# A change to a kernel

A Trainium2 kernel in raw Bass. Each change is traced through the code before it is run; then its result is given, and at the end why.

## The inputs

The reference program's inputs, by name, type and shape:

~~~text
x: float32 [32, 128, 128]
ctx_2048: float32 [32, 128, 256]
itok_Bx1_68_817: int32 [32, 1]
g_xattn: float32 [1]
g_ffn: float32 [1]
L0_xattn_b: float32 [128]
L0_ffn_wi: float32 [512, 128]
L0_ffn_bi: float32 [512]
L0_ffn_wo: float32 [128, 512]
L0_ffn_bo: float32 [128]
L0_ffn_lora_A: float32 [8, 16, 128]
L0_ffn_lora_B: float32 [8, 512, 16]
L0_ffn_gate_w: float32 [8, 128]
L0_ffn_gate_b: float32 [8]
~~~

## The kernel

This version passes the check below. Parts that the changes do not touch are left out, as marked.

~~~python
from contextlib import ExitStack
import concourse.bass as bass
from concourse import mybir
ALU = mybir.AluOpType
ACT = mybir.ActivationFunctionType
AX = mybir.AxisListType
F32 = mybir.dt.float32
BF16 = mybir.dt.bfloat16
I32 = mybir.dt.int32
MASK = -1.0e12
EPS = 1.0e-5
QPART = [0, 0, 1, 1, 0, 2]
KPART = [0, 1, 0, 1, 2, 0]
TERM_STEP = 15
BIAS_ROW = 120
MAX_ROW = 125
PARTS = 3
def flamingo(nc, x, ctx, seq_len, g_xattn, g_ffn, b, wi, bi, wo, bo, lora_a, lora_b, gate_w, gate_b, out):
    B, S, D = x.shape
    H = 16
    DH = D // H
    F = wi.shape[0]
    E, R, _ = lora_a.shape
    FC = F // 128
    PAIRS = B // 2
    QUADS = B // 4
    SLOTS = 3
    CH = 4
    G = 4
    GT = 4
    GROUPS = B // GT
    UW = E * R + E
    STACK_DMAS = 11
    es = ExitStack()
    with es:
        def sb(name, shape, dt):
            return es.enter_context(nc.sbuf_tensor(name, shape, dt))
        def psum(name, shape, dt):
            return es.enter_context(nc.psum_tensor(name, shape, dt))
        def sem(name):
            return es.enter_context(nc.semaphore(name))
        X = sb("X", [128, B, D], F32)
        V = sb("V", [128, B, D], F32)
        ident = sb("ident", [128, 128], F32)
        identb = sb("identb", [128, 128], BF16)
        onesf = sb("onesf", [128, 128], F32)
        onesb = sb("onesb", [128, 512], BF16)
        zeros = sb("zeros", [128, 1], F32)
        half_neg = sb("half_neg", [128, B], F32)
        seq_row = sb("seq_row", [128, B], I32)
        qscale = sb("qscale", [128, B], F32)
        gates = sb("gates", [128, 2], F32)
        tanh_g = sb("tanh_g", [128, 2], F32)
        seq_col = sb("seq_col", [B, 1], I32)
        seq_colf = sb("seq_colf", [B, 1], F32)
        key_id = sb("key_id", [B, S], F32)
        b_rows = sb("b_rows", [B, S], F32)
        mask_rows = sb("mask_rows", [B, S], F32)
        bias_rows = sb("bias_rows", [B, S], F32)
        bias_rest = sb("bias_rest", [B, S], F32)
        bias_part = sb("bias_part", [B, PARTS, S], BF16)
# ... lines 62 to 72 left out
        rest = sb("rest", [128, 512], F32)
        part = [sb(f"part{i}", [128, 2, 2, 512], BF16) for i in range(PARTS)]
# ... lines 75 to 80 left out
        vpad = sb("vpad", [128, 2, CH * 137], F32)
# ... lines 82 to 121 left out
        o_acc, qk_t, o_t = bank[4:7]
        bank_out = bank_max[:, :].bitcast(F32)
        s_x = [sem(f"s_x{i}") for i in range(QUADS)]
        s_v = [sem(f"s_v{i}") for i in range(QUADS)]
        s_k = [sem(f"s_k{i}") for i in range(2)]
        s_small = sem("s_small")
        s_w = sem("s_w")
        s_pool_const = sem("s_pool_const")
        s_dve_const = sem("s_dve_const")
        s_bias = sem("s_bias")
        s_line = sem("s_line")
        s_zero = [sem(f"s_zero{i}") for i in range(SLOTS)]
        s_fixed = [sem(f"s_fixed{i}") for i in range(SLOTS)]
        s_tanh = sem("s_tanh")
# ... lines 136 to 140 left out
        s_scale = sem("s_scale")
# ... lines 142 to 145 left out
        s_t1 = sem("s_t1")
        s_full = sem("s_full")
        s_rest = sem("s_rest")
        s_t2 = sem("s_t2")
        s_t3 = sem("s_t3")
# ... lines 151 to 159 left out
        s_vpad = sem("s_vpad")
# ... lines 161 to 179 left out
        s_o = sem("s_o")
        s_fin = sem("s_fin")
        s_out = [sem("s_out0"), sem("s_out1")]
        BATCHES = [(0, 4), (4, 8), (8, B)]
        NNORM = 5
        NMS = 4
        NST2 = 10
        NGATE = 21
        NFIN = 2 * GT
        POOL_CONSTS = 11
        words = stack[:, :, :, :].bitcast(F32)
        def reuse(slot, row, rows):
            return words[:, slot, row:row + rows, :]
# ... lines 193 to 199 left out
        res = reuse(0, 1, 2).rearrange("p s (t d) -> p s t d", t=GT)
        def pair_cols(t, p):
            return t[:, (p // 2) % 2, :, 256 * (p % 2):256 * (p % 2) + 256]
        def halves(t):
            return t[:, :].rearrange("p (s c) -> p s c", s=2)
        def v_window(n, c, g):
            at = (c * G + g) * 32
            return vpad[:, n % 2, at:at + 32]
        def v_column(c):
            return (DH + 1) * c if c < CH - 1 else 0
        def chunk_bank(i):
            return bank[i % 3]
        def bank_cols(t):
            return t[:, :].rearrange("p (j k) -> p j k", j=G)
        block = es.enter_context(nc.Block())
        @block.sync
        def _(sp):
            ctx_t = ctx.rearrange("b s d -> s b d")
            x_t = x.rearrange("b s d -> s b d")
            def load_k(Q):
                if Q >= 2:
                    sp.wait_ge(s_kperm, 2 * (Q - 1))
                sp.dma_start(kin[:, Q % 2, :, :], ctx_t[:, 4 * Q:4 * Q + 4, 0:D]).then_inc(s_k[Q % 2], 16)
            def load_x(Q):
                sp.dma_start(X[:, 4 * Q:4 * Q + 4, :], x_t[:, 4 * Q:4 * Q + 4, :]).then_inc(s_x[Q], 16)
            def load_v(Q):
                sp.dma_start(V[:, 4 * Q:4 * Q + 4, :], ctx_t[:, 4 * Q:4 * Q + 4, D:2 * D]).then_inc(s_v[Q], 16)
            def rows_of_ones(s):
                sp.wait_ge(s_zero[s], 2)
                sp.dma_start(stack[BIAS_ROW:BIAS_ROW + PARTS, s, :, 0:512],
                             onesb[0:PARTS, None, :].to_broadcast([PARTS, H, 512])).then_inc(s_fixed[s], 16)
                sp.dma_start(stack[MAX_ROW:MAX_ROW + PARTS, s, :, 512:1024],
                             onesb[0:PARTS, None, :].to_broadcast([PARTS, H, 512])).then_inc(s_fixed[s], 16)
            def rows(s, r, lo, hi):
                return stack[r:r + TERM_STEP * (DH - 1) + 1:TERM_STEP, s, :, lo:hi]
            def bias_to_stack(Q):
                if Q >= SLOTS:
                    sp.wait_ge(s_sc2, 4 * CH * (Q - SLOTS + 1))
                sp.dma_start(stack[BIAS_ROW:BIAS_ROW + PARTS, Q % SLOTS, :, 512:1024],
                             bias_line[:, None, 512 * Q:512 * Q + 512].to_broadcast([PARTS, H, 512])
                             ).then_inc(s_stack[Q % SLOTS], 16)
            def part_to_stack(Q, i):
                s, t = Q % SLOTS, Q % 2
                sp.wait_ge((s_t1, s_t2, s_t3)[i], 2 * (Q + 1))
                for r in range(len(QPART)):
                    if QPART[r] == i and KPART[r] == i:
                        sp.dma_start(rows(s, r, 0, 1024),
                                     part[i][:, t, :, :].rearrange("p s c -> p (s c)")).then_inc(s_stack[s], 16)
                    elif QPART[r] == i:
                        sp.dma_start(rows(s, r, 0, 512), part[i][:, t, 0, :]).then_inc(s_stack[s], 16)
                    elif KPART[r] == i:
                        sp.dma_start(rows(s, r, 512, 1024), part[i][:, t, 1, :]).then_inc(s_stack[s], 16)
            def max_to_stack(p):
                sp.wait_ge(s_mTc, p + 1)
                c0 = 256 * (p % 2)
                sp.dma_start(stack[MAX_ROW:MAX_ROW + PARTS, (p // 2) % SLOTS, :, c0:c0 + 256],
                             max_rows[:, p % 2, :]).then_inc(s_maxrow[p % 4], 16)
            def load_weights():
# ... lines 258 to 264 left out
                with nc.allow_non_contiguous_dma(reason="512 biases to columns, once"):
                    sp.dma_start(bi_col[:, :], bi.rearrange("(c p) -> p c", p=128)).then_inc(s_w, 16)
                sp.dma_start(bo_rows[:, :], bo.rearrange("(o k) -> o k", o=1).to_broadcast([128, D])).then_inc(s_w, 16)
                sp.dma_start(gb_rows[:, :], gate_b.rearrange("(o k) -> o k", o=1).to_broadcast([128, E])).then_inc(s_w, 16)
            load_x(0)
            load_k(0)
            load_x(1)
            load_k(1)
            for Q in range(2, QUADS):
                load_x(Q)
            sp.wait_ge(s_bias, 6)
            for i in range(PARTS):
                sp.dma_start(bias_line[i:i + 1, :].rearrange("p (b k) -> p b k", b=B),
                             bias_part[:, i, :]).then_inc(s_line, 16)
            sp.wait_ge(s_pool_const, 4)
            rows_of_ones(0)
            sp.wait_ge(s_line, 16 * PARTS)
            bias_to_stack(0)
            for i in range(PARTS):
                part_to_stack(0, i)
            load_v(0)
            load_k(2)
            rows_of_ones(1)
            for q in range(PAIRS + 1):
                Q = q // 2 + 1
                if q == 1:
                    rows_of_ones(2)
                if q % 2 == 1 and Q < QUADS:
                    part_to_stack(Q, 1)
                    part_to_stack(Q, 2)
                if q % 2 == 0 and Q < QUADS:
                    bias_to_stack(Q)
                if q >= 1:
                    max_to_stack(q - 1)
                if q % 2 == 0 and Q < QUADS:
                    part_to_stack(Q, 0)
                    if Q + 2 < QUADS:
                        load_k(Q + 2)
# ... lines 303 to 310 left out
            sp.wait_ge(s_out[1], 16 * (GROUPS // 2))
        @block.gpsimd
        def _(pool):
            pool.memset(ident[:, :], 0.0).then_inc(s_pool_const, 1)
            pool.memset(identb[:, :], 0.0).then_inc(s_pool_const, 1)
            pool.memset(onesf[:, :], 1.0).then_inc(s_pool_const, 1)
            pool.memset(onesb[:, :], 1.0).then_inc(s_pool_const, 1)
            pool.wait_ge(s_pool_const, 2)
            for m in (ident, identb):
                pool.affine_select(out=m[:, :], in_=m[:, :], compare_op=ALU.not_equal, fill=1.0, base=0,
                                   pattern=[[-1, 128]], channel_multiplier=1).then_inc(s_pool_const, 1)
            pool.memset(half_neg[:, :], -0.5).then_inc(s_pool_const, 1)
            pool.iota(key_id[:, :], pattern=[[1, S]], base=0, channel_multiplier=0,
                      allow_small_or_imprecise_dtypes=True).then_inc(s_pool_const, 1)
            pool.memset(zeros[:, :], 0.0).then_inc(s_pool_const, 1)
            pool.iota(first[:, :], pattern=[[-1, E]], base=E, channel_multiplier=0,
                      allow_small_or_imprecise_dtypes=True).then_inc(s_pool_const, 1)
            pool.memset(vpad[:, :, :], 0.0).then_inc(s_pool_const, 1)
            pool.wait_ge(s_pool_const, POOL_CONSTS)
            for s in range(2):
                for c in range(CH):
                    for g in range(G):
                        at = (c * G + g) * 32 + v_column(c) + DH
                        last = pool.memset(vpad[:, s, at:at + 1], 1.0)
                    last.then_inc(s_vpad, 1)
            def perm(t):
                return t.rearrange("p b (h d) -> p b d h", h=H)
            def rsqrt(k):
                lo, hi = BATCHES[k]
                pool.wait_ge(s_var, k + 1)
                pool.tensor_tensor(rstd[:, lo:hi], veps[:, lo:hi], half_neg[:, lo:hi], ALU.pow).then_inc(s_pow, 1)
            def permute_k(p):
                pool.wait_ge(s_k[(p // 2) % 2], 16 * (p // 4 + 1))
                if p >= 2:
                    pool.wait_ge(s_qkT, p - 1)
                pool.tensor_copy(kperm[:, p % 2, :, :].rearrange("p b (d h) -> p b d h", h=H),
                                 perm(kin[:, (p // 2) % 2, 2 * (p % 2):2 * (p % 2) + 2, :])).then_inc(s_kperm, 1)
            def normalise(p):
                pool.wait_ge(s_scale, 2 * (min(p // 2, len(BATCHES) - 1) + 1))
                if p >= 2:
                    pool.wait_ge(s_qkT, p - 1)
                for i in range(2):
                    pool.tensor_scalar(xhat[:, p % 2, i, :].rearrange("p (d h) -> p d h", h=H),
                                       X[:, 2 * p + i, :].rearrange("p (h d) -> p d h", h=H),
                                       qmul[:, 2 * p + i:2 * p + i + 1], qadd[:, 2 * p + i:2 * p + i + 1],
                                       ALU.mult, ALU.add).then_inc(s_xhat, 1)
            def place_v(n):
                if n % 4 == 0:
                    pool.wait_ge(s_v[n // 4], 16)
                if n >= 2:
                    pool.wait_ge(s_pv, CH * (n - 1))
                else:
                    pool.wait_ge(s_vpad, 2 * CH)
                v = V[:, n, :].rearrange("p (c g d) -> p c g d", c=CH, g=G)
                dst = vpad[:, n % 2, :].rearrange("p (c w) -> p c w", c=CH)[:, 0:CH - 1, 0:128]
                pool.tensor_copy(dst.rearrange("p c (g w) -> p c g w", g=G)[:, :, :, 0:DH],
                                 v[:, 0:CH - 1, :, :]).then_inc(s_vpad, 1)
                dst = vpad[:, n % 2, 128 * (CH - 1):128 * CH].rearrange("p (g w) -> p g w", g=G)
                pool.tensor_copy(dst[:, :, 0:DH], v[:, CH - 1, :, :]).then_inc(s_vpad, 1)
            def first_rest(p):
                pool.wait_ge(s_full, p + 1)
                if p >= 1:
                    pool.wait_ge(s_t2, p)
                    pool.wait_ge(s_t3, p)
                pool.tensor_tensor(halves(rest), halves(full), pair_cols(part[0], p), ALU.subtract).then_inc(s_rest, 1)
            def third_part(p):
                pool.wait_ge(s_t2, p + 1)
                pool.tensor_tensor(pair_cols(part[2], p), halves(rest), pair_cols(part[1], p),
                                   ALU.subtract).then_inc(s_t3, 1)
            for q in range(-4, PAIRS + 3):
                if 0 <= q + 4 < PAIRS:
                    if q in (-4, -2, -1):
                        rsqrt((-4, -2, -1).index(q))
                    permute_k(q + 4)
                if 0 <= 2 * q - 3 < B:
                    place_v(2 * q - 3)
                if 0 <= q + 4 < PAIRS:
                    normalise(q + 4)
                if 0 <= q + 3 < PAIRS:
                    first_rest(q + 3)
                if 0 <= 2 * q - 2 < B:
                    place_v(2 * q - 2)
                if 0 <= q + 3 < PAIRS:
                    third_part(q + 3)
            for g in range(GROUPS):
                pool.wait_ge(s_stat2, NST2 * g + 9)
                pool.tensor_tensor(rstd2[:, :], veps2[:, :], half_neg[:, 0:GT], ALU.pow).then_inc(s_pow2, 1)
        @block.scalar
        def _(act):
            act.dma_start(seq_row[:, :], seq_len.rearrange("b o -> o b").to_broadcast([128, B])).then_inc(s_small, 16)
            act.dma_start(seq_col[:, :], seq_len).then_inc(s_small, 16)
            act.dma_start(b_rows[:, :], b.rearrange("(o k) -> o k", o=1).to_broadcast([B, S])).then_inc(s_small, 16)
            act.dma_start(gates[:, 0:1], g_xattn.rearrange("(o k) -> o k", o=1).to_broadcast([128, 1])).then_inc(s_small, 16)
            act.dma_start(gates[:, 1:2], g_ffn.rearrange("(o k) -> o k", o=1).to_broadcast([128, 1])).then_inc(s_small, 16)
            act.wait_ge(s_small, 80)
            act.activation(tanh_g[:, :], gates[:, :], ACT.Tanh).then_inc(s_tanh, 1)
            def zero_half(s):
                half = words[:, s, H // 2:H, :]
                act.activation(half, zeros[:, 0:1, None].to_broadcast([128, H // 2, 512]), ACT.Copy).then_inc(s_zero[s], 1)
            def copy_weights(i):
                dst = (wiT, woT, bT)[i][:, :, :].rearrange("p c f -> p (c f)") if i < 3 else agT[:, :]
                act.wait_ge(s_wT, i + 1)
                act.activation(dst, qk_t[:, 0:dst.shape[1]], ACT.Copy).then_inc(s_wTc, 1)
            def first_part(p):
                act.wait_ge(s_qkT, p + 1)
                if p >= 4:
                    old = p // 2 - 2
                    act.wait_ge(s_stack[old % SLOTS], 16 * STACK_DMAS * (old // SLOTS + 1))
                act.activation(pair_cols(part[0], p), halves(qk_t), ACT.Copy).then_inc(s_t1, 1)
            def float_copy(p):
                if p >= 1:
                    act.wait_ge(s_rest, p)
                act.activation(full[:, :], qk_t[:, :], ACT.Copy).then_inc(s_full, 1)
            def second_part(p):
                act.wait_ge(s_rest, p + 1)
                act.activation(pair_cols(part[1], p), halves(rest), ACT.Copy).then_inc(s_t2, 1)
            def exps(n, c):
                i = CH * n + c
# ... lines 429 to 432 left out
            def copy_o(n):
                act.wait_ge(s_pv, CH * (n + 1))
                if n >= 2:
                    act.wait_ge(s_oT, n - 1)
                act.activation(o_rows[:, n % 2, :], o_acc[:, 0:256], ACT.Copy).then_inc(s_oc, 1)
            def copy_max(p):
                act.wait_ge(s_mT, p + 1)
                if p >= 2:
                    act.wait_ge(s_maxrow[(p - 2) % 4], 16 * ((p - 2) // 4 + 1))
                act.activation(max_rows[:, p % 2, :], bank_max[0:PARTS * H, 0:256], ACT.Copy).then_inc(s_mTc, 1)
            act.wait_ge(s_pool_const, POOL_CONSTS)
            zero_half(0)
            for q in range(-3, PAIRS + 3):
                for i in range(2):
                    n = 2 * (q - 2) + i
                    for c in range(CH):
                        if 0 <= n < B:
                            exps(n, c)
                        if c == 1 and 0 <= n - 1 < B:
                            copy_o(n - 1)
                        if i == 0:
                            if c == 2 and 0 <= q + 3 < PAIRS:
                                first_part(q + 3)
                            if c == 3 and 0 <= q + 3 < PAIRS:
                                float_copy(q + 3)
                            if c == 3 and 0 <= q - (PAIRS - 3) < 4:
                                copy_weights(q - (PAIRS - 3))
                        else:
                            if c == 0 and 0 <= q - 1 < PAIRS:
                                copy_max(q - 1)
                            if c == 2 and 0 <= q + 3 < PAIRS:
                                second_part(q + 3)
                if q in (-2, -1):
                    zero_half(q + 3)
            def normalise(g):
                act.wait_ge(s_stat2, NST2 * (g + 1))
                act.wait_ge(s_pow2, g + 1)
                if g >= 1:
                    act.wait_ge(s_xT, g)
                for t in range(GT):
                    act.activation(xhat2[:, t, :], X[:, GT * g + t, :], ACT.Identity, bias=nmean2[:, t:t + 1],
                                   scale=rstd2[:, t:t + 1]).then_inc(s_xh2, 1)
            def copy_xT(g):
                act.wait_ge(s_xT, g + 1)
                if g >= 2:
                    act.wait_ge(s_d, FC * (g - 1))
                act.activation(xT[:, g % 2, :], qk_t[:, :], ACT.Copy).then_inc(s_xTc, 1)
            def gate_exp(g):
                act.wait_ge(s_gate, NGATE * g + 4)
                act.activation(lexp[:, :, :], lsh[:, :, :], ACT.Exp).then_inc(s_gexp, 1)
# ... lines 483 to 511 left out
        def _(pe):
            pe.wait_ge(s_pool_const, 6)
            def transpose_weights(k):
                if k == 0:
                    pe.wait_ge(s_w, 16 * 11)
                    pe.wait_ge(s_full, PAIRS)
                else:
                    pe.wait_ge(s_wTc, k)
                if k == 3:
                    pe.transpose(qk_t[:, 0:128], a_in[:, :], ident[:, :])
                    mm = pe.transpose(qk_t[:, 128:UW], gw_in[:, :], ident[0:E, 0:E])
                elif k == 4:
                    pe.wait_ge(s_shift, 2)
                    for c in range(FC):
                        mm = pe.matmul(qk_t[:, 0:D], bi_wide[:, c, :], woT[:, c, :], start=(c == 0), stop=(c == FC - 1))
                else:
                    for c in range(FC):
                        src = (wi_in[:, c, :], wo_in[:, c * 128:(c + 1) * 128],
                               b_in[:, c, :, :].rearrange("p e r -> p (e r)"))[k]
                        mm = pe.transpose(qk_t[:, c * 128:(c + 1) * 128], src, ident[:, :])
                mm.then_inc(s_wT, 1)
            def transpose_k(p):
                pe.wait_ge(s_kperm, p + 1)
                if p >= 1:
                    pe.wait_ge(s_full, p)
                for i in range(2):
                    pe.transpose(qk_t[:, 256 + i * 128:256 + (i + 1) * 128], kperm[:, p % 2, i, :], ident[:, :])
            def transpose_q(p):
                pe.wait_ge(s_xhat, 2 * (p + 1))
                for i in range(2):
                    mm = pe.transpose(qk_t[:, i * 128:(i + 1) * 128], xhat[:, p % 2, i, :], ident[:, :])
                mm.then_inc(s_qkT, 1)
            def pass1(n, c):
                i, Q, s = CH * n + c, n // 4, (n // 4) % SLOTS
                if c == 0 and n % 4 == 0:
                    pe.wait_ge(s_stack[s], 16 * STACK_DMAS * (Q // SLOTS + 1))
                    if Q < SLOTS:
                        pe.wait_ge(s_fixed[s], 32)
# ... lines 550 to 557 left out
            def transpose_max(p):
                pe.wait_ge(s_msplit, NMS * (p + 1))
                if p >= 1:
                    pe.wait_ge(s_mTc, p)
                for i in range(2):
                    mm = pe.transpose(bank_max[0:PARTS * H, i * 128:(i + 1) * 128],
                                      max_part[:, p % 2, i, :, :].rearrange("p t h -> p (t h)"), identb[:, :])
                mm.then_inc(s_mT, 1)
# ... lines 566 to 577 left out
            def weigh_v(n, c):
                i = CH * n + c
                if c == 0:
                    pe.wait_ge(s_vpad, 2 * CH + 2 * (n + 1))
                    if n >= 1:
                        pe.wait_ge(s_oc, n)
# ... lines 584 to 594 left out
                for i in range(2):
                    mm = pe.transpose(o_t[:, i * 128:(i + 1) * 128], o_rows[:, n % 2, i * 128:(i + 1) * 128], ident[:, :])
                mm.then_inc(s_oT, 1)
            for q in range(-3, PAIRS + 3):
                for i in range(2):
                    m, n = 2 * q + i, 2 * (q - 2) + i
                    for c in range(CH):
# ... lines 602 to 605 left out
                        if i == 0:
                            if c == 1 and 0 <= q - 1 < PAIRS:
                                transpose_max(q - 1)
                            if c == 0 and 0 <= q + 3 < PAIRS:
                                transpose_k(q + 3)
                            if c == 2 and 0 <= q + 3 < PAIRS:
                                transpose_q(q + 3)
                            if c == 2 and 0 <= q - (PAIRS - 3) < 5:
                                transpose_weights(q - (PAIRS - 3))
# ... lines 615 to 659 left out
            def out_weights(g):
                pe.wait_ge(s_hs, FC * (g + 1))
                if g >= 1:
                    pe.wait_ge(s_fin, NFIN * g)
                for t in range(GT):
                    for c in range(FC):
                        mm = pe.matmul(bank_out[:, t * 128:(t + 1) * 128], hsum[:, c, t * 128:(t + 1) * 128], woT[:, c, :],
                                       start=(c == 0), stop=(c == FC - 1))
                mm.then_inc(s_o, 1)
# ... lines 669 to 688 left out
                    out_weights(g)
        @block.vector
        def _(dve):
            def zero_half(s):
                dve.memset(words[:, s, 0:H // 2, :], 0.0).then_inc(s_zero[s], 1)
            zero_half(0)
            dve.wait_ge(s_small, 80)
            dve.tensor_scalar(qscale[:, :], seq_row[:, :], 0.0, float(DH) ** -0.5, ALU.is_gt,
                              ALU.mult).then_inc(s_dve_const, 1)
            dve.tensor_copy(seq_colf[:, :], seq_col[:, :]).then_inc(s_bias, 1)
            dve.wait_ge(s_pool_const, 8)
            dve.wait_ge(s_bias, 1)
            dve.tensor_scalar(mask_rows[:, :], key_id[:, :], seq_colf[:, 0:1], MASK, ALU.is_ge,
                              ALU.mult).then_inc(s_bias, 1)
            dve.wait_ge(s_bias, 2)
            dve.tensor_tensor(bias_rows[:, :], mask_rows[:, :], b_rows[:, :], ALU.add).then_inc(s_bias, 1)
            dve.wait_ge(s_bias, 3)
            dve.tensor_copy(bias_part[:, 0, :], bias_rows[:, :]).then_inc(s_bias, 1)
            dve.wait_ge(s_bias, 4)
            dve.tensor_tensor(bias_rest[:, :], bias_rows[:, :], bias_part[:, 0, :], ALU.subtract).then_inc(s_bias, 1)
            dve.wait_ge(s_bias, 5)
            dve.tensor_copy(bias_part[:, 1, :], bias_rest[:, :]).then_inc(s_dve_const, 1)
            dve.wait_ge(s_dve_const, 2)
            dve.tensor_tensor(bias_part[:, 2, :], bias_rest[:, :], bias_part[:, 1, :], ALU.subtract).then_inc(s_bias, 1)
            def stats1(Q):
                dve.wait_ge(s_x[Q], 16)
                for n in range(4 * Q, 4 * Q + 4):
                    dve.bn_stats(stats[:, n, :], X[:, n, :]).then_inc(s_stat, 1)
                for k in range(4):
                    dve.wait_ge(s_stat, 8 * Q + k + 1)
                    dve.bn_aggr(mv[:, 4 * Q + k, :], stats[:, 4 * Q + k, :]).then_inc(s_stat, 1)
            def variances1(k):
                lo, hi = BATCHES[k]
                dve.wait_ge(s_stat, 2 * hi)
                dve.tensor_scalar(veps[:, lo:hi], mv[:, lo:hi, 1], EPS, None, ALU.add).then_inc(s_var, 1)
            def scales1(k):
                lo, hi = BATCHES[k]
                dve.wait_ge(s_pow, k + 1)
                dve.wait_ge(s_dve_const, 1)
                dve.tensor_tensor(qmul[:, lo:hi], rstd[:, lo:hi], qscale[:, lo:hi], ALU.mult).then_inc(s_scale, 1)
                dve.wait_ge(s_scale, 2 * k + 1)
                dve.scalar_tensor_tensor(out=qadd[:, lo:hi], in0=mv[:, lo:hi, 0], scalar=-1.0, in1=qmul[:, lo:hi],
                                         op0=ALU.mult, op1=ALU.mult).then_inc(s_scale, 1)
            stats1(0)
            variances1(0)
            stats1(1)
            scales1(0)
            variances1(1)
            zero_half(1)
            scales1(1)
            for Q in range(2, QUADS):
                stats1(Q)
            variances1(2)
            zero_half(2)
            scales1(2)
            def row_max(n, c):
                i, p = CH * n + c, n // 2
                dve.wait_ge(s_sc1, i + 1)
                dve.tensor_reduce(negmax[:, p % 2, n % 2, c * G:(c + 1) * G], bank_cols(sc1[i % 2]), AX.X, ALU.max,
                                  negate=True).then_inc(s_max, 1)
            def split_max(p, step):
                o = NMS * p
                src = negmax[:, p % 2, :, :]
                dst = max_part[:, p % 2, :, :, :]
                if step == 0:
                    dve.wait_ge(s_max, 2 * CH * (p + 1))
                    if p >= 2:
                        dve.wait_ge(s_mT, p - 1)
                    dve.tensor_copy(dst[:, :, 0, :], src).then_inc(s_msplit, 1)
                elif step == 1:
                    dve.wait_ge(s_msplit, o + 1)
                    dve.tensor_tensor(max_rest[:, :, :], src, dst[:, :, 0, :], ALU.subtract).then_inc(s_msplit, 1)
                elif step == 2:
                    dve.wait_ge(s_msplit, o + 2)
                    dve.tensor_copy(dst[:, :, 1, :], max_rest[:, :, :]).then_inc(s_msplit, 1)
                else:
                    dve.wait_ge(s_msplit, o + 3)
                    dve.tensor_tensor(dst[:, :, 2, :], max_rest[:, :, :], dst[:, :, 1, :],
                                      ALU.subtract).then_inc(s_msplit, 1)
            def add_attention(n, step):
                o = NNORM * n
                C3 = CH - 1
                a = o_t[:, 0:128].rearrange("p (g w) -> p g w", g=G)
                z = o_t[:, 128:256].rearrange("p (g w) -> p g w", g=G)
                sums = a[:, :, 0:9 * C3].rearrange("p g (c w) -> p c g w", c=C3)
                rs = rsum[:, n % 2, :, :]
                on = o_norm[:, n % 2, :, :, :]
                if step == 0:
                    dve.wait_ge(s_oT, n + 1)
                    dve.reciprocal(rs[:, 0:C3, :], sums[:, :, :, DH]).then_inc(s_norm, 1)
                elif step == 1:
                    dve.reciprocal(rs[:, C3, :], z[:, :, DH]).then_inc(s_norm, 1)
                elif step == 2:
                    dve.wait_ge(s_norm, o + 2)
                    dve.tensor_tensor(on[:, 0:C3, :, :], sums[:, :, :, 0:DH],
                                      rs[:, 0:C3, :, None].to_broadcast([128, C3, G, DH]), ALU.mult).then_inc(s_norm, 1)
                    dve.tensor_tensor(on[:, C3, :, :], z[:, :, 0:DH],
                                      rs[:, C3, :, None].to_broadcast([128, G, DH]), ALU.mult).then_inc(s_norm, 1)
                else:
                    if n == 0:
                        dve.wait_ge(s_tanh, 1)
                    dve.wait_ge(s_norm, o + 4)
                    dve.scalar_tensor_tensor(out=X[:, n, :], in0=on.rearrange("p c g d -> p (c g d)"),
                                             scalar=tanh_g[:, 0:1], in1=X[:, n, :], op0=ALU.mult,
                                             op1=ALU.add).then_inc(s_norm, 1)
            for q in range(PAIRS + 3):
                for i in range(2):
# ... lines 796 to 813 left out
                                add_attention(o, c + 1)
                        if i == 1 and c == 3 and 0 <= q < PAIRS:
                            split_max(q, 0)
                    if q == PAIRS - 3 and i == 1:
                        dve.wait_ge(s_w, 16 * 11)
                        dve.tensor_scalar(nbi_col[:, :], bi_col[:, :], -1.0, None, ALU.mult).then_inc(s_shift, 1)
                        dve.tensor_copy(bi_wide[:, :, :],
                                        bi_col[:, :, None].to_broadcast([128, FC, 128])).then_inc(s_shift, 1)
            dve.wait_ge(s_wT, 5)
            dve.scalar_tensor_tensor(out=shift[:, :], in0=bo_rows[:, :], scalar=2.0, in1=qk_t[:, 0:D],
                                     op0=ALU.mult, op1=ALU.add).then_inc(s_shift, 1)
            def stats2_of(g):
                o = NST2 * g
# ... lines 827 to 833 left out
                dve.wait_ge(s_stat2, o + 8)
                dve.tensor_scalar(veps2[:, :], mv2[:, :, 1], EPS, None, ALU.add).then_inc(s_stat2, 1)
            def shifts2(g):
                dve.wait_ge(s_pow2, g + 1)
                dve.scalar_tensor_tensor(out=nmean2[:, :], in0=mv2[:, :, 0], scalar=-1.0, in1=rstd2[:, :],
                                         op0=ALU.mult, op1=ALU.mult).then_inc(s_stat2, 1)
            def wide(t):
                return t[:, :, None].to_broadcast([128, GT, E])
# ... lines 842 to 845 left out
            def last_step():
                dve.wait_ge(s_gate, steps[0])
# ... lines 848 to 937 left out
_INS = ["x", "ctx_2048", "itok_Bx1_68_817", "g_xattn", "g_ffn", "L0_xattn_b", "L0_ffn_wi", "L0_ffn_bi", "L0_ffn_wo",
        "L0_ffn_bo", "L0_ffn_lora_A", "L0_ffn_lora_B", "L0_ffn_gate_w", "L0_ffn_gate_b"]
def kernel(**inputs):
# ... lines 941 to 946 left out
    for name in _INS:
        a = _np.ascontiguousarray(inputs[name])
        arrays[f"in_{name}_dram"] = a
        args.append(nc.dram_tensor(f"in_{name}_dram", a.shape, _mybir.dt.from_np(a.dtype), kind="ExternalInput").ap())
    shape = inputs["x"].shape
    args.append(nc.dram_tensor("out_0_dram", shape, _mybir.dt.float32, kind="ExternalOutput").ap())
# ... lines 953 to 956 left out
~~~

## The check

Each version is built for the chip and then run in the instruction-level simulator with its race detector on. The run must end, and the outputs must be finite and agree with the reference within bounds. A version can fail by a data race, a semaphore race, a deadlock, NaN or inf, wrong values, a read of memory that it has not written, or a refusal by the build. The simulator fills memory that was never written with NaN and refuses most reads of bytes that still belong to an earlier tile.

## Change 1, to the kernel above

~~~diff
--- before.py
+++ after.py
@@ -43,7 +43,6 @@
         V = sb("V", [128, B, D], F32)
         ident = sb("ident", [128, 128], F32)
         identb = sb("identb", [128, 128], BF16)
-        onesf = sb("onesf", [128, 128], F32)
         onesb = sb("onesb", [128, 512], BF16)
         zeros = sb("zeros", [128, 1], F32)
         half_neg = sb("half_neg", [128, B], F32)
@@ -124,7 +123,9 @@
         s_x = [sem(f"s_x{i}") for i in range(QUADS)]
         s_v = [sem(f"s_v{i}") for i in range(QUADS)]
         s_k = [sem(f"s_k{i}") for i in range(2)]
-        s_small = sem("s_small")
+        s_seq = sem("s_seq")
+        s_b = sem("s_b")
+        s_gates = sem("s_gates")
         s_w = sem("s_w")
         s_pool_const = sem("s_pool_const")
         s_dve_const = sem("s_dve_const")
@@ -180,13 +181,14 @@
         s_o = sem("s_o")
         s_fin = sem("s_fin")
         s_out = [sem("s_out0"), sem("s_out1")]
-        BATCHES = [(0, 4), (4, 8), (8, B)]
+        LEAD = 4
+        BATCHES = [(0, 4), (4, 8), (8, 16), (16, B)]
         NNORM = 5
         NMS = 4
         NST2 = 10
         NGATE = 21
         NFIN = 2 * GT
-        POOL_CONSTS = 11
+        POOL_CONSTS = 10
         words = stack[:, :, :, :].bitcast(F32)
         def reuse(slot, row, rows):
             return words[:, slot, row:row + rows, :]
@@ -225,7 +227,7 @@
             def load_v(Q):
                 sp.dma_start(V[:, 4 * Q:4 * Q + 4, :], ctx_t[:, 4 * Q:4 * Q + 4, D:2 * D]).then_inc(s_v[Q], 16)
             def rows_of_ones(s):
-                sp.wait_ge(s_zero[s], 2)
+                sp.wait_ge(s_zero[s], 4)
                 sp.dma_start(stack[BIAS_ROW:BIAS_ROW + PARTS, s, :, 0:512],
                              onesb[0:PARTS, None, :].to_broadcast([PARTS, H, 512])).then_inc(s_fixed[s], 16)
                 sp.dma_start(stack[MAX_ROW:MAX_ROW + PARTS, s, :, 512:1024],
@@ -270,6 +272,7 @@
             load_k(0)
             load_x(1)
             load_k(1)
+            sp.dma_start(b_rows[:, :], b.rearrange("(o k) -> o k", o=1).to_broadcast([B, S])).then_inc(s_b, 16)
             for Q in range(2, QUADS):
                 load_x(Q)
             sp.wait_ge(s_bias, 6)
@@ -277,26 +280,28 @@
                 sp.dma_start(bias_line[i:i + 1, :].rearrange("p (b k) -> p b k", b=B),
                              bias_part[:, i, :]).then_inc(s_line, 16)
             sp.wait_ge(s_pool_const, 4)
-            rows_of_ones(0)
-            sp.wait_ge(s_line, 16 * PARTS)
-            bias_to_stack(0)
-            for i in range(PARTS):
-                part_to_stack(0, i)
-            load_v(0)
-            load_k(2)
-            rows_of_ones(1)
+            for Q in range(LEAD // 2):
+                rows_of_ones(Q)
+                if Q == 0:
+                    sp.wait_ge(s_line, 16 * PARTS)
+                bias_to_stack(Q)
+                for i in range(PARTS):
+                    part_to_stack(Q, i)
+                load_v(Q)
+                load_k(Q + 2)
+            sp.dma_start(gates[:, 0:1], g_xattn.rearrange("(o k) -> o k", o=1).to_broadcast([128, 1])).then_inc(s_gates, 16)
+            sp.dma_start(gates[:, 1:2], g_ffn.rearrange("(o k) -> o k", o=1).to_broadcast([128, 1])).then_inc(s_gates, 16)
+            rows_of_ones(SLOTS - 1)
             for q in range(PAIRS + 1):
                 Q = q // 2 + 1
-                if q == 1:
-                    rows_of_ones(2)
-                if q % 2 == 1 and Q < QUADS:
+                if q % 2 == 1 and LEAD // 2 <= Q < QUADS:
                     part_to_stack(Q, 1)
                     part_to_stack(Q, 2)
-                if q % 2 == 0 and Q < QUADS:
+                if q % 2 == 0 and LEAD // 2 <= Q < QUADS:
                     bias_to_stack(Q)
                 if q >= 1:
                     max_to_stack(q - 1)
-                if q % 2 == 0 and Q < QUADS:
+                if q % 2 == 0 and LEAD // 2 <= Q < QUADS:
                     part_to_stack(Q, 0)
                     if Q + 2 < QUADS:
                         load_k(Q + 2)
@@ -311,33 +316,35 @@
             sp.wait_ge(s_out[1], 16 * (GROUPS // 2))
         @block.gpsimd
         def _(pool):
+            pool.memset(zeros[:, :], 0.0).then_inc(s_pool_const, 1)
             pool.memset(ident[:, :], 0.0).then_inc(s_pool_const, 1)
             pool.memset(identb[:, :], 0.0).then_inc(s_pool_const, 1)
-            pool.memset(onesf[:, :], 1.0).then_inc(s_pool_const, 1)
             pool.memset(onesb[:, :], 1.0).then_inc(s_pool_const, 1)
-            pool.wait_ge(s_pool_const, 2)
+            pool.wait_ge(s_pool_const, 3)
             for m in (ident, identb):
                 pool.affine_select(out=m[:, :], in_=m[:, :], compare_op=ALU.not_equal, fill=1.0, base=0,
                                    pattern=[[-1, 128]], channel_multiplier=1).then_inc(s_pool_const, 1)
             pool.memset(half_neg[:, :], -0.5).then_inc(s_pool_const, 1)
             pool.iota(key_id[:, :], pattern=[[1, S]], base=0, channel_multiplier=0,
                       allow_small_or_imprecise_dtypes=True).then_inc(s_pool_const, 1)
-            pool.memset(zeros[:, :], 0.0).then_inc(s_pool_const, 1)
             pool.iota(first[:, :], pattern=[[-1, E]], base=E, channel_multiplier=0,
                       allow_small_or_imprecise_dtypes=True).then_inc(s_pool_const, 1)
-            pool.memset(vpad[:, :, :], 0.0).then_inc(s_pool_const, 1)
-            pool.wait_ge(s_pool_const, POOL_CONSTS)
-            for s in range(2):
-                for c in range(CH):
-                    for g in range(G):
-                        at = (c * G + g) * 32 + v_column(c) + DH
-                        last = pool.memset(vpad[:, s, at:at + 1], 1.0)
-                    last.then_inc(s_vpad, 1)
+            def ones_beside_v():
+                pool.memset(vpad[:, :, :], 0.0).then_inc(s_pool_const, 1)
+                pool.wait_ge(s_pool_const, POOL_CONSTS)
+                for s in range(2):
+                    for c in range(CH):
+                        for g in range(G):
+                            at = (c * G + g) * 32 + v_column(c) + DH
+                            last = pool.memset(vpad[:, s, at:at + 1], 1.0)
+                        last.then_inc(s_vpad, 1)
             def perm(t):
                 return t.rearrange("p b (h d) -> p b d h", h=H)
             def rsqrt(k):
                 lo, hi = BATCHES[k]
                 pool.wait_ge(s_var, k + 1)
+                if k == 0:
+                    pool.wait_ge(s_pool_const, 7)
                 pool.tensor_tensor(rstd[:, lo:hi], veps[:, lo:hi], half_neg[:, lo:hi], ALU.pow).then_inc(s_pow, 1)
             def permute_k(p):
                 pool.wait_ge(s_k[(p // 2) % 2], 16 * (p // 4 + 1))
@@ -346,7 +353,8 @@
                 pool.tensor_copy(kperm[:, p % 2, :, :].rearrange("p b (d h) -> p b d h", h=H),
                                  perm(kin[:, (p // 2) % 2, 2 * (p % 2):2 * (p % 2) + 2, :])).then_inc(s_kperm, 1)
             def normalise(p):
-                pool.wait_ge(s_scale, 2 * (min(p // 2, len(BATCHES) - 1) + 1))
+                batch = [2 * p < hi for lo, hi in BATCHES].index(True)
+                pool.wait_ge(s_scale, 2 * (batch + 1))
                 if p >= 2:
                     pool.wait_ge(s_qkT, p - 1)
                 for i in range(2):
@@ -368,45 +376,46 @@
                 dst = vpad[:, n % 2, 128 * (CH - 1):128 * CH].rearrange("p (g w) -> p g w", g=G)
                 pool.tensor_copy(dst[:, :, 0:DH], v[:, CH - 1, :, :]).then_inc(s_vpad, 1)
             def first_rest(p):
-                pool.wait_ge(s_full, p + 1)
-                if p >= 1:
-                    pool.wait_ge(s_t2, p)
-                    pool.wait_ge(s_t3, p)
+                pool.wait_ge(s_full, p - LEAD + 1)
+                pool.wait_ge(s_t2, p)
+                pool.wait_ge(s_t3, p)
                 pool.tensor_tensor(halves(rest), halves(full), pair_cols(part[0], p), ALU.subtract).then_inc(s_rest, 1)
             def third_part(p):
                 pool.wait_ge(s_t2, p + 1)
                 pool.tensor_tensor(pair_cols(part[2], p), halves(rest), pair_cols(part[1], p),
                                    ALU.subtract).then_inc(s_t3, 1)
-            for q in range(-4, PAIRS + 3):
-                if 0 <= q + 4 < PAIRS:
-                    if q in (-4, -2, -1):
-                        rsqrt((-4, -2, -1).index(q))
+            for p in range(LEAD):
+                permute_k(p)
+                if p < 2:
+                    rsqrt(p)
+                normalise(p)
+            ones_beside_v()
+            rsqrt(2)
+            for q in range(PAIRS + 3):
+                if q + 4 < PAIRS:
+                    if q == 2:
+                        rsqrt(3)
                     permute_k(q + 4)
                 if 0 <= 2 * q - 3 < B:
                     place_v(2 * q - 3)
-                if 0 <= q + 4 < PAIRS:
+                if q + 4 < PAIRS:
                     normalise(q + 4)
-                if 0 <= q + 3 < PAIRS:
+                if LEAD <= q + 3 < PAIRS:
                     first_rest(q + 3)
                 if 0 <= 2 * q - 2 < B:
                     place_v(2 * q - 2)
-                if 0 <= q + 3 < PAIRS:
+                if LEAD <= q + 3 < PAIRS:
                     third_part(q + 3)
             for g in range(GROUPS):
                 pool.wait_ge(s_stat2, NST2 * g + 9)
                 pool.tensor_tensor(rstd2[:, :], veps2[:, :], half_neg[:, 0:GT], ALU.pow).then_inc(s_pow2, 1)
         @block.scalar
         def _(act):
-            act.dma_start(seq_row[:, :], seq_len.rearrange("b o -> o b").to_broadcast([128, B])).then_inc(s_small, 16)
-            act.dma_start(seq_col[:, :], seq_len).then_inc(s_small, 16)
-            act.dma_start(b_rows[:, :], b.rearrange("(o k) -> o k", o=1).to_broadcast([B, S])).then_inc(s_small, 16)
-            act.dma_start(gates[:, 0:1], g_xattn.rearrange("(o k) -> o k", o=1).to_broadcast([128, 1])).then_inc(s_small, 16)
-            act.dma_start(gates[:, 1:2], g_ffn.rearrange("(o k) -> o k", o=1).to_broadcast([128, 1])).then_inc(s_small, 16)
-            act.wait_ge(s_small, 80)
-            act.activation(tanh_g[:, :], gates[:, :], ACT.Tanh).then_inc(s_tanh, 1)
-            def zero_half(s):
-                half = words[:, s, H // 2:H, :]
-                act.activation(half, zeros[:, 0:1, None].to_broadcast([128, H // 2, 512]), ACT.Copy).then_inc(s_zero[s], 1)
+            act.dma_start(seq_row[:, :], seq_len.rearrange("b o -> o b").to_broadcast([128, B])).then_inc(s_seq, 16)
+            act.dma_start(seq_col[:, :], seq_len).then_inc(s_seq, 16)
+            def zero(s, quarter):
+                dst = words[:, s, H // 4 * quarter:H // 4 * (quarter + 1), :]
+                act.activation(dst, zeros[:, 0:1, None].to_broadcast([128, H // 4, 512]), ACT.Copy).then_inc(s_zero[s], 1)
             def copy_weights(i):
                 dst = (wiT, woT, bT)[i][:, :, :].rearrange("p c f -> p (c f)") if i < 3 else agT[:, :]
                 act.wait_ge(s_wT, i + 1)
@@ -418,8 +427,7 @@
                     act.wait_ge(s_stack[old % SLOTS], 16 * STACK_DMAS * (old // SLOTS + 1))
                 act.activation(pair_cols(part[0], p), halves(qk_t), ACT.Copy).then_inc(s_t1, 1)
             def float_copy(p):
-                if p >= 1:
-                    act.wait_ge(s_rest, p)
+                act.wait_ge(s_rest, p)
                 act.activation(full[:, :], qk_t[:, :], ACT.Copy).then_inc(s_full, 1)
             def second_part(p):
                 act.wait_ge(s_rest, p + 1)
@@ -440,9 +448,20 @@
                 if p >= 2:
                     act.wait_ge(s_maxrow[(p - 2) % 4], 16 * ((p - 2) // 4 + 1))
                 act.activation(max_rows[:, p % 2, :], bank_max[0:PARTS * H, 0:256], ACT.Copy).then_inc(s_mTc, 1)
-            act.wait_ge(s_pool_const, POOL_CONSTS)
-            zero_half(0)
-            for q in range(-3, PAIRS + 3):
+            act.wait_ge(s_pool_const, 1)
+            zero(0, 2)
+            zero(0, 3)
+            for p in range(LEAD):
+                first_part(p)
+                second_part(p)
+                if p >= 1:
+                    zero(1, p)
+            act.wait_ge(s_gates, 32)
+            act.activation(tanh_g[:, :], gates[:, :], ACT.Tanh).then_inc(s_tanh, 1)
+            for q in range(PAIRS + 3):
+                if q < 2:
+                    zero(2, 2 * q)
+                    zero(2, 2 * q + 1)
                 for i in range(2):
                     n = 2 * (q - 2) + i
                     for c in range(CH):
@@ -451,19 +470,17 @@
                         if c == 1 and 0 <= n - 1 < B:
                             copy_o(n - 1)
                         if i == 0:
-                            if c == 2 and 0 <= q + 3 < PAIRS:
+                            if c == 2 and LEAD <= q + 3 < PAIRS:
                                 first_part(q + 3)
-                            if c == 3 and 0 <= q + 3 < PAIRS:
+                            if c == 3 and LEAD <= q + 3 < PAIRS:
                                 float_copy(q + 3)
                             if c == 3 and 0 <= q - (PAIRS - 3) < 4:
                                 copy_weights(q - (PAIRS - 3))
                         else:
                             if c == 0 and 0 <= q - 1 < PAIRS:
                                 copy_max(q - 1)
-                            if c == 2 and 0 <= q + 3 < PAIRS:
+                            if c == 2 and LEAD <= q + 3 < PAIRS:
                                 second_part(q + 3)
-                if q in (-2, -1):
-                    zero_half(q + 3)
             def normalise(g):
                 act.wait_ge(s_stat2, NST2 * (g + 1))
                 act.wait_ge(s_pow2, g + 1)
@@ -514,7 +531,7 @@
             def transpose_weights(k):
                 if k == 0:
                     pe.wait_ge(s_w, 16 * 11)
-                    pe.wait_ge(s_full, PAIRS)
+                    pe.wait_ge(s_full, PAIRS - LEAD)
                 else:
                     pe.wait_ge(s_wTc, k)
                 if k == 3:
@@ -532,8 +549,10 @@
                 mm.then_inc(s_wT, 1)
             def transpose_k(p):
                 pe.wait_ge(s_kperm, p + 1)
-                if p >= 1:
-                    pe.wait_ge(s_full, p)
+                if p > LEAD:
+                    pe.wait_ge(s_full, p - LEAD)
+                elif p >= 1:
+                    pe.wait_ge(s_rest, p)
                 for i in range(2):
                     pe.transpose(qk_t[:, 256 + i * 128:256 + (i + 1) * 128], kperm[:, p % 2, i, :], ident[:, :])
             def transpose_q(p):
@@ -595,7 +614,10 @@
                 for i in range(2):
                     mm = pe.transpose(o_t[:, i * 128:(i + 1) * 128], o_rows[:, n % 2, i * 128:(i + 1) * 128], ident[:, :])
                 mm.then_inc(s_oT, 1)
-            for q in range(-3, PAIRS + 3):
+            for p in range(LEAD):
+                transpose_k(p)
+                transpose_q(p)
+            for q in range(PAIRS + 3):
                 for i in range(2):
                     m, n = 2 * q + i, 2 * (q - 2) + i
                     for c in range(CH):
@@ -606,9 +628,9 @@
                         if i == 0:
                             if c == 1 and 0 <= q - 1 < PAIRS:
                                 transpose_max(q - 1)
-                            if c == 0 and 0 <= q + 3 < PAIRS:
+                            if c == 0 and LEAD <= q + 3 < PAIRS:
                                 transpose_k(q + 3)
-                            if c == 2 and 0 <= q + 3 < PAIRS:
+                            if c == 2 and LEAD <= q + 3 < PAIRS:
                                 transpose_q(q + 3)
                             if c == 2 and 0 <= q - (PAIRS - 3) < 5:
                                 transpose_weights(q - (PAIRS - 3))
@@ -689,27 +711,8 @@
                     out_weights(g)
         @block.vector
         def _(dve):
-            def zero_half(s):
-                dve.memset(words[:, s, 0:H // 2, :], 0.0).then_inc(s_zero[s], 1)
-            zero_half(0)
-            dve.wait_ge(s_small, 80)
-            dve.tensor_scalar(qscale[:, :], seq_row[:, :], 0.0, float(DH) ** -0.5, ALU.is_gt,
-                              ALU.mult).then_inc(s_dve_const, 1)
-            dve.tensor_copy(seq_colf[:, :], seq_col[:, :]).then_inc(s_bias, 1)
-            dve.wait_ge(s_pool_const, 8)
-            dve.wait_ge(s_bias, 1)
-            dve.tensor_scalar(mask_rows[:, :], key_id[:, :], seq_colf[:, 0:1], MASK, ALU.is_ge,
-                              ALU.mult).then_inc(s_bias, 1)
-            dve.wait_ge(s_bias, 2)
-            dve.tensor_tensor(bias_rows[:, :], mask_rows[:, :], b_rows[:, :], ALU.add).then_inc(s_bias, 1)
-            dve.wait_ge(s_bias, 3)
-            dve.tensor_copy(bias_part[:, 0, :], bias_rows[:, :]).then_inc(s_bias, 1)
-            dve.wait_ge(s_bias, 4)
-            dve.tensor_tensor(bias_rest[:, :], bias_rows[:, :], bias_part[:, 0, :], ALU.subtract).then_inc(s_bias, 1)
-            dve.wait_ge(s_bias, 5)
-            dve.tensor_copy(bias_part[:, 1, :], bias_rest[:, :]).then_inc(s_dve_const, 1)
-            dve.wait_ge(s_dve_const, 2)
-            dve.tensor_tensor(bias_part[:, 2, :], bias_rest[:, :], bias_part[:, 1, :], ALU.subtract).then_inc(s_bias, 1)
+            def zero(s, quarter):
+                dve.memset(words[:, s, H // 4 * quarter:H // 4 * (quarter + 1), :], 0.0).then_inc(s_zero[s], 1)
             def stats1(Q):
                 dve.wait_ge(s_x[Q], 16)
                 for n in range(4 * Q, 4 * Q + 4):
@@ -729,17 +732,51 @@
                 dve.wait_ge(s_scale, 2 * k + 1)
                 dve.scalar_tensor_tensor(out=qadd[:, lo:hi], in0=mv[:, lo:hi, 0], scalar=-1.0, in1=qmul[:, lo:hi],
                                          op0=ALU.mult, op1=ALU.mult).then_inc(s_scale, 1)
+            def first_rest(p):
+                dve.wait_ge(s_t1, p + 1)
+                if p >= 1:
+                    dve.wait_ge(s_t2, p)
+                    dve.wait_ge(s_t3, p)
+                dve.tensor_tensor(halves(rest), halves(qk_t), pair_cols(part[0], p), ALU.subtract).then_inc(s_rest, 1)
+            def third_part(p):
+                dve.wait_ge(s_t2, p + 1)
+                dve.tensor_tensor(pair_cols(part[2], p), halves(rest), pair_cols(part[1], p),
+                                  ALU.subtract).then_inc(s_t3, 1)
+            zero(0, 0)
             stats1(0)
             variances1(0)
+            dve.wait_ge(s_seq, 32)
+            dve.tensor_scalar(qscale[:, :], seq_row[:, :], 0.0, float(DH) ** -0.5, ALU.is_gt,
+                              ALU.mult).then_inc(s_dve_const, 1)
             stats1(1)
             scales1(0)
             variances1(1)
-            zero_half(1)
+            zero(0, 1)
             scales1(1)
-            for Q in range(2, QUADS):
-                stats1(Q)
-            variances1(2)
-            zero_half(2)
+            dve.wait_ge(s_b, 16)
+            dve.tensor_copy(seq_colf[:, :], seq_col[:, :]).then_inc(s_bias, 1)
+            dve.wait_ge(s_pool_const, 8)
+            dve.wait_ge(s_bias, 1)
+            dve.tensor_scalar(mask_rows[:, :], key_id[:, :], seq_colf[:, 0:1], MASK, ALU.is_ge,
+                              ALU.mult).then_inc(s_bias, 1)
+            dve.wait_ge(s_bias, 2)
+            dve.tensor_tensor(bias_rows[:, :], mask_rows[:, :], b_rows[:, :], ALU.add).then_inc(s_bias, 1)
+            dve.wait_ge(s_bias, 3)
+            dve.tensor_copy(bias_part[:, 0, :], bias_rows[:, :]).then_inc(s_bias, 1)
+            dve.wait_ge(s_bias, 4)
+            dve.tensor_tensor(bias_rest[:, :], bias_rows[:, :], bias_part[:, 0, :], ALU.subtract).then_inc(s_bias, 1)
+            dve.wait_ge(s_bias, 5)
+            dve.tensor_copy(bias_part[:, 1, :], bias_rest[:, :]).then_inc(s_dve_const, 1)
+            dve.wait_ge(s_dve_const, 2)
+            dve.tensor_tensor(bias_part[:, 2, :], bias_rest[:, :], bias_part[:, 1, :], ALU.subtract).then_inc(s_bias, 1)
+            for p in range(LEAD):
+                first_rest(p)
+                if p < 2:
+                    stats1(2 + p)
+                third_part(p)
+                if p == 1:
+                    variances1(2)
+                    zero(1, 0)
             scales1(2)
             def row_max(n, c):
                 i, p = CH * n + c, n // 2
@@ -814,6 +851,12 @@
                                 add_attention(o, c + 1)
                         if i == 1 and c == 3 and 0 <= q < PAIRS:
                             split_max(q, 0)
+                        if q < 2 and c in (0, 2) and i == 0:
+                            stats1(LEAD + 2 * q + c // 2)
+                if q == 1:
+                    variances1(3)
+                if q == 2:
+                    scales1(3)
                     if q == PAIRS - 3 and i == 1:
                         dve.wait_ge(s_w, 16 * 11)
                         dve.tensor_scalar(nbi_col[:, :], bi_col[:, :], -1.0, None, ALU.mult).then_inc(s_shift, 1)
~~~

### Trace

1. The hunks in order.
   - `onesf` is removed.
   - `s_small` is split into `s_seq`, `s_b`, `s_gates`.
   - `LEAD = 4`, a fourth batch, and `POOL_CONSTS` 11 to 10.
   - `rows_of_ones` waits for 4 instead of 2.
   - SP: `b_rows` load added. Quads 0 and 1 go through a lead loop, gates are loaded after it, and slot 2 ones come before the q loop.
   - Pool: constants reordered, vpad ones moved into `ones_beside_v`, `rsqrt` waits for 7, `normalise` picks its batch by range. `first_rest` and `third_part` only for p >= 4, with a prologue.
   - ACT: `zero` by quarters, a lead loop, tanh moved, `float_copy` only for p >= 4.
   - PE: `s_full` counts shifted by LEAD, `transpose_k` waits on `s_rest` for p <= 4, a lead loop.
   - DVE: bias code moved, own `first_rest` and `third_part` for p < 4, stats spread out, `variances1(3)` and `scales1(3)` added in the main loop.

2. Shape. The DVE calls `stats1` for 0, 1, 2, 3, then `stats1(LEAD + 2 * q + c // 2)` for q = 0, 1 and c = 0, 2, giving 4, 5, 6, 7. `s_x` has QUADS entries, so index 7 needs QUADS >= 8. `variances1(3)` waits for `2 * hi` = 2B, and eight quads raise `s_stat` to 64, so B = 32, PAIRS = 16, QUADS = 8.

3. Pool constants. Order: zeros 1, ident 2, identb 3, onesb 4, two selects 5 and 6, half_neg 7, key_id 8, first 9, vpad 10. Waits: ACT 1 (zeros), Pool 3 (both identities), SP 4 (onesb), PE 6 (selects), rsqrt 7 (half_neg), DVE 8 (key_id), `ones_beside_v` 10. Each names its producer. A use of `onesf` in the omitted lines cannot be seen; no printed line reads it.

4. Split small loads. `s_seq` receives 32 from two DMAs; DVE waits 32 before `qscale`, and `seq_colf` follows on the same engine. `s_b` receives 16, waited before `bias_rows`. `s_gates` receives 32, waited by ACT before tanh. All are full counts, which is what the Trainium skill's DMA page requires for landed data.

5. Zero counts against `wait_ge(s_zero[s], 4)`. Slot 0: ACT quarters 2, 3 and DVE 0, 1. Slot 1: ACT `zero(1, p)` for p = 1, 2, 3 and DVE `zero(1, 0)`. Slot 2: ACT 0, 1 at q = 0 and 2, 3 at q = 1. Four each, every quarter once.

6. Can the lead pairs race on `qk_t`? Pair 0: PE writes, `s_qkT` = 1. ACT `first_part(0)` reads, `s_t1` = 1. DVE waits `s_t1` >= 1, then reads `qk_t`, so the two readers do not overlap in the bank. `s_rest` = 1 releases ACT `second_part(0)` and PE `transpose_k(1)`. Pair 3 is the same with 4. `rest` is rewritten only after `s_t2` >= p and `s_t3` >= p. Ordered.

7. Handover from DVE to Pool at pair 4. PE `transpose_k(4)` takes the branch `elif p >= 1` and waits `s_rest` >= 4. ACT `float_copy(4)` waits `s_rest` >= 4 and makes `s_full` 1. Pool `first_rest(4)` waits `s_full` >= 1, `s_t2` >= 4, `s_t3` >= 4, so DVE's increments on `s_rest` and `s_t3` are all complete before Pool adds the fifth. `transpose_k(5)` waits `s_full` >= 1. Last: `s_full` reaches 12, and `transpose_weights(0)` waits PAIRS - LEAD = 12. No semaphore race here.

8. Does the prologue stall? Pool: `permute_k(0)`, `rsqrt(0)` needs `s_var` 1, `normalise(0)` needs `s_scale` 2. DVE reaches `scales1(0)` after `stats1(1)`, needing `s_pow` 1. `rsqrt(1)` needs `s_var` 2, which follows `scales1(0)`; `normalise(2)` needs `s_scale` 4 from `scales1(1)`. `rsqrt(2)` needs `s_var` 3, issued at lead p = 1 after four `stats1` calls (`s_stat` = 32). DVE `first_rest(0..3)` needs ACT, PE and Pool work of pairs 0 to 3 only. Nothing circular.

9. SP in the lead. Stack DMAs per quad: one bias, then part 0 gives 5, part 1 gives 3, part 2 gives 2, total 11, equal to `STACK_DMAS`. For Q = 0, parts wait 2, then `load_k(2)` waits `s_kperm` >= 2. `rows_of_ones(1)` waits for ACT `zero(1, 3)`, which depends on `s_rest` 4 and not on SP's later commands. For Q = 1, parts wait 4 and `load_k(3)` waits `s_kperm` >= 4. Gates follow; ACT reaches its gate wait after its lead loop, and SP by then waits for nothing later on ACT. `rows_of_ones(2)` needs ACT's zeroing at the start of q = 1, before any exps. Where `load_v(Q)` stands in the SP loop is left out.

10. Batch 3. Pool's q = 2 `rsqrt(3)` waits `s_var` >= 4, given after DVE's q = 1. The first user is `normalise(8)` at Pool q = 4: 16 < 32 selects batch 3, wait 8. DVE `scales1(3)` at q = 2 waits `s_pow` >= 4, available from Pool q = 2. Pair 7 has 14 < 16, batch 2, wait 6. Closed by `pool.wait_ge(s_scale, 2 * (batch + 1))`.

11. What do the lines inserted there do to the lines below them? The added lines stand at the depth of `for i in range(2):`:
   `if q == 1:` / `variances1(3)` / `if q == 2:` / `scales1(3)`.
   The next line, unchanged, is one level deeper: `if q == PAIRS - 3 and i == 1:`. Before, that depth was the body of `for i`. Now it is the body of `if q == 2:`. It is syntactically valid, since it aligns with `scales1(3)`. At q = 2 the inner test is 2 == 13, false. At q = 13 the outer test is false. So the body, `wait_ge(s_w, 16 * 11)`, the `nbi_col` write and the `bi_wide` write, is never emitted.

12. Who needs those increments? Both writes carried `then_inc(s_shift, 1)`. PE at q = 17 reaches k = 4: `pe.wait_ge(s_shift, 2)`, then the matmuls over `bi_wide` and `mm.then_inc(s_wT, 1)`, the fifth. The only other printed increment of `s_shift` is DVE's `shift` write, which stands after `dve.wait_ge(s_wT, 5)`. PE waits for `s_shift` 2 with its value 0; DVE waits for `s_wT` 5 with its value 4. Even that third increment alone would give 1, not 2. Neither can move.

13. Do earlier weight steps mask this? k = 0 needs `s_full` 12, and k = 1 to 3 need `s_wTc`, given by ACT `copy_weights`. These pass, so PE arrives at k = 4 and stops. Because PE never gets past the wait, the unwritten `bi_wide` is not read, and NaN from it cannot come first.

14. Weighing. The lead pairs, the handover at pair 4 and the batch 3 counts close by printed waits. The captured `if` is certain on every schedule: PE and DVE stand at `s_shift >= 2` and `s_wT >= 5` for ever. Omitted lines such as `pass1`, `exps` and `weigh_v` could hide another fault, but no printed line shows one earlier. The forecast is a deadlock near the end of the attention phase.

Verdict before the run: it deadlocks (chance of passing: 2 in 100).

### Result

The version deadlocked.

~~~text
DeadlockException: Deadlock detected!
simulate(): machine quiescent with 41 timeline(s) still parked — deadlock:
  core 0 I-1261: parked on SemWait { wait: SyncWait { sync_type: semaphore, id: 160, ant_name: Some("s_sc2"), wait_mode: sem_ge_imm, wait_value: Some(124), wait_reg: None }, receive_overhead_ns: 4 }
  core 0 I-261: parked on SemWait { wait: SyncWait { sync_type: semaphore, id: 183, ant_name: Some("s_fin"), wait_mode: sem_ge_imm, wait_value: Some(8), wait_reg: None }, receive_overhead_ns: 0 }
  core 0 I-3762: parked on SemWait { wait: SyncWait { sync_type: semaphore, id: 135, ant_name: Some("s_shift"), wait_mode: sem_ge_imm, wait_value: Some(2), wait_reg: None }, receive_overhead_ns: 29 }
  core 0 I-5154: parked on SemWait { wait: SyncWait { sync_type: semaphore, id: 165, ant_name: Some("s_oT"), wait_mode: sem_ge_imm, wait_value: Some(30), wait_reg: None }, receive_overhead_ns: 7 }
[cut]
~~~

## Trying a fix

Steps 11 and 12 found this: the parked `s_shift` wait for 2 is `pe.wait_ge(s_shift, 2)`, starved of both increments. The `s_sc2`, `s_oT` and `s_fin` waits likely follow from it; the message is cut. The repair restores the captured `if` to `for i`.

~~~diff
--- before.py
+++ after.py
@@ -854,8 +854,4 @@
                         if q < 2 and c in (0, 2) and i == 0:
                             stats1(LEAD + 2 * q + c // 2)
-                if q == 1:
-                    variances1(3)
-                if q == 2:
-                    scales1(3)
                     if q == PAIRS - 3 and i == 1:
                         dve.wait_ge(s_w, 16 * 11)
@@ -863,4 +859,8 @@
                         dve.tensor_copy(bi_wide[:, :, :],
                                         bi_col[:, :, None].to_broadcast([128, FC, 128])).then_inc(s_shift, 1)
+                if q == 1:
+                    variances1(3)
+                if q == 2:
+                    scales1(3)
             dve.wait_ge(s_wT, 5)
             dve.scalar_tensor_tensor(out=shift[:, :], in0=bo_rows[:, :], scalar=2.0, in1=qk_t[:, 0:D],
~~~

At `q == 13` and `i == 1` the DVE again emits both writes, so `s_shift` reaches 2 before PE needs it at q = 17. `variances1(3)` and `scales1(3)` keep their places after q = 1 and q = 2. No count or buffer changes. The remaining risk is a fault in the later phase that the deadlock hid, such as an omitted line that relied on an old wait; the printed counts there close, so a pass is expected. Chance of passing: 88 in 100.

The patched version passed the check.

The run confirms that restoring the block to `for i` removes the deadlock and that no fault behind it fails the check; the patched version was not run on a chip. The patch cures the fault and gives up nothing of the change. "No count or buffer changes" holds for the values that the waits name and for the sizes of the buffers. But the DVE again emits its wait on `s_w` and its writes of `nbi_col` and `bi_wide`, and the emitted `s_shift` increments go from one to three. The link to the three other waits was a guess resting partly on left-out lines.

## Why change 1 failed

A statement belongs to the header that its indentation selects, and a wait whose increments were never emitted cannot be met. The first comes from Python, the second from the code's semaphore counts. Before the change, the line above the block was part of the deeper loop over `c`, so the dedent closed that loop and left the block in `for i`. A chip would hang as well, by the same code (not run).

The trace in hindsight. The forecast of a deadlock was right, and steps 11 and 12 decided it.

Step 12 likely goes too far in "DVE waits for `s_wT` 5 with its value 4". The message shows a wait for `s_oT` 30, which fits `add_attention(29, 0)`, since PE at q = 17 has stopped before the later transposes. DVE would then be parked earlier in its program. Step 14 repeats the point in "PE and DVE stand at `s_shift >= 2` and `s_wT >= 5` for ever"; the message bears out the PE half. No cycle is needed, because one emitted `s_shift` increment can never meet a wait for 2.

The passing run of the patched version settles the doubts on left-out lines in steps 3, 9 and 14 as far as the check reaches: none of those lines hid a fault that fails it. The trace named no second fault, and none showed.

To carry over. When statements are inserted at a shallower depth just before an unchanged, deeper block, check which header now owns that block. Then check that every semaphore increment inside it is still emitted for the waits that count on it.
